# A change to a kernel

A Trainium2 kernel in Tile for eight cores. Each change is traced through the code before it is run; then its result is given, and at the end why.

## The inputs

From the reference program:

~~~python
kernel_name = 'mk_adj_resnorm_d2_adj_r2_dde396'
_drawn_inputs = setup_float32
def setup_float32(seed: int=0):
    np.random.seed(seed)
    _w = jnp.asarray
    def _rec_inputs():
        import jax
        import jax.numpy as jnp
        _gk = jax.random.key(0)
        x = -0.0005207 + 1.001 * jax.random.normal(jax.random.fold_in(_gk, 1), (8192, 128), jnp.float32)
        _a = jax.random.bernoulli(jax.random.fold_in(_gk, 2), 0.000488281, (8192, 8192))
        _a = jnp.logical_or(_a, jnp.eye(8192, dtype=bool))
        _af = _a.astype(jnp.float32)
        _af = _af * jax.random.uniform(jax.random.fold_in(_gk, 3), (8192, 8192), jnp.float32, 0.05, 1)
        adj = _af
        return (x, adj)
    x, adj = _rec_inputs()
    def _L0_gnn_setup():
        import jax, jax.numpy as jnp
        import numpy as np
        ALPHA = 0.1
        N, F = (8192, 128)
        key = jax.random.key(0)
        k1, k2, k3 = jax.random.split(key, 3)
        x = jax.random.normal(k1, (N, F), dtype=jnp.float32)
        adj = jax.random.uniform(k2, (N, N), dtype=jnp.float32)
        h = jax.random.normal(k3, (N, F), dtype=jnp.float32)
        return {'x': x, 'adj': adj, 'h': h}
    _L0_gnn_all = _L0_gnn_setup()
    _L0_gnn_in = {k: v for k, v in _L0_gnn_all.items() if k in ('h',)}
    del _L0_gnn_all
    def _L1_gnn_setup():
        import jax, jax.numpy as jnp
        import numpy as np
        N, IN_DIM, OUT_DIM = (4096, 128, 128)
        key = jax.random.key(0)
        k1, k2, k3, k4 = jax.random.split(key, 4)
        X = jax.random.normal(k1, (N, IN_DIM), dtype=jnp.float32)
        A = jax.random.uniform(k2, (N, N), dtype=jnp.float32)
        bound = 1.0 / np.sqrt(IN_DIM)
        W = jax.random.uniform(k3, (OUT_DIM, IN_DIM), minval=-bound, maxval=bound, dtype=jnp.float32)
        b = jax.random.uniform(k4, (OUT_DIM,), minval=-bound, maxval=bound, dtype=jnp.float32)
        return {'X': X, 'A': A, 'W': W, 'b': b}
    _L1_gnn_all = _L1_gnn_setup()
    _L1_gnn_in = {k: v for k, v in _L1_gnn_all.items() if k in ('W', 'b')}
    del _L1_gnn_all
    return {'x': x, 'adj': adj, 'L0_gnn_h': _L0_gnn_in['h'], 'L1_gnn_W': _L1_gnn_in['W'], 'L1_gnn_b': _L1_gnn_in['b']}
def setup_float32(seed=0):
    import zlib
    import numpy as np
    out = dict(_drawn_inputs(seed))
    spreads = {}
    factors = {}
    for name, (base, spread) in spreads.items():
        noise = np.random.default_rng([zlib.crc32(name.encode()), seed]).standard_normal(out[name].shape)
        drawn = base * np.exp(spread * noise) if base else spread * noise
        out[name] = jnp.asarray(drawn.astype(out[name].dtype))
    for name, factor in factors.items():
        out[name] = (out[name] * factor).astype(out[name].dtype)
    return out
def setup_inputs():
    return {k: jnp.asarray(v).astype(jnp.bfloat16) for k, v in setup_float32(0).items()}
~~~

## The kernel

This version passes the check below.

~~~python
import concourse.bass as bass
from concourse import mybir
from concourse.masks import make_identity
BF = mybir.dt.bfloat16
F32 = mybir.dt.float32
ACT = mybir.ActivationFunctionType
ALU = mybir.AluOpType
ENG = mybir.EngineType
NG = 8
XP = 130
def input_shard_spec():
    rows = (("core_a", "core_b", "hbm"), None)
    return {"adj": rows, "L0_gnn_h": rows}
def kernel(tc, ins, outs):
    nc = tc.nc
    x, adj, h = ins["x"], ins["adj"], ins["L0_gnn_h"]
    W, b = ins["L1_gnn_W"], ins["L1_gnn_b"]
    out = outs[0]
    pid = nc.gpsimd.partition_id()
    groups = [list(range(8))]
    with (
        tc.sbuf_pool(name="big", bufs=1) as big,
        tc.sbuf_pool(name="stage", bufs=5) as stp,
        tc.sbuf_pool(name="xst", bufs=3) as xst,
        tc.sbuf_pool(name="small", bufs=2) as sm,
        tc.psum_pool(name="ps1", bufs=2) as ps1,
        tc.psum_pool(name="pst", bufs=1) as pst,
        tc.psum_pool(name="ps2", bufs=1) as ps2,
    ):
        adjT = [[big.tile([128, 16, 4, 32, 2], BF, name=f"adjT{g}_{hf}") for hf in range(2)] for g in range(NG)]
        xa = big.tile([128, 8, 8, XP], BF, name="xa", tag="u")
        hs = big.tile([128, 8, 128], BF, name="hs")
        res = [big.tile([128, 128], F32, name=f"res{g}") for g in range(NG)]
        zsend = [big.tile([128, 128], BF, name=f"zs{g}") for g in range(NG)]
        zall = [big.tile([128, 8, 128], BF, name=f"zall{g}") for g in range(NG)]
        ofin = [big.tile([128, 128], BF, name=f"ofin{g}") for g in range(NG)]
        dinv = big.tile([128, NG], F32, name="dinv")
        ident = big.tile([128, 128], BF, name="ident")
        wT = big.tile([128, 128], BF, name="wT")
        bb = big.tile([128, 128], BF, name="bb")
        epsb = big.tile([128, 1], F32, name="epsb")
        oneb = big.tile([128, 1], F32, name="oneb")
        av = adj.rearrange("(t q g) (c a l) -> g t a q c l", t=4, q=32, g=8, c=8, a=4)
        xv = x.rearrange("(c P r) f -> c P r f", c=8, P=128)
        nc.vector.memset(xa[:, :, :, 128:129], 1.0)
        nc.vector.memset(epsb[:], 1e-5)
        nc.vector.memset(oneb[:], 1.0)
        for c in range(8):
            xs = xst.tile([128, 8, 128], BF, name="xs")
            nc.gpsimd.dma_start(out=xs[:], in_=xv[c])
            nc.scalar.copy(xa[:, c, :, 0:128], xs[:])
        nc.scalar.dma_start(out=hs[:], in_=h.rearrange("(P r) f -> P r f", P=128))
        make_identity(nc, ident[:])
        nc.gpsimd.dma_start(out=bb[:], in_=b[:].partition_broadcast(128))
        wsb = sm.tile([128, 128], BF, name="wsb")
        nc.gpsimd.dma_start(out=wsb[:], in_=W[:, :])
        nc.gpsimd.tensor_scalar(hs[:], hs[:], 0.1, 0.0, op0=ALU.mult, op1=ALU.add)
        pacc = [ps2.tile([128, 2, 128], F32, name=f"pacc{k}") for k in range(4)]
        def load(g):
            for t in range(4):
                st = stp.tile([128, 8, 256], BF, name="st")
                for a in range(4):
                    eng = nc.scalar if a == 3 or (a == 2 and t % 2 == 1) else nc.sync
                    eng.dma_start(out=st[32 * a : 32 * a + 32], in_=av[g, t, a])
                w = st[:].rearrange("P c l -> P (c l)").bitcast(F32).rearrange("P (c p b) -> P c b p", c=8, b=4)
                for hf in range(2):
                    d = adjT[g][hf][:].rearrange("P k t q o -> P (k t q o)").bitcast(F32)
                    d = d.rearrange("P (c b t q) -> P t c b q", c=4, b=4, t=4)
                    nc.vector.transpose(d[:, t], w[:, 4 * hf : 4 * hf + 4])
        def blk(g, c, r):
            return adjT[g][c // 4][:, (c % 4) * 4 + r // 2, :, :, r % 2].rearrange("P t q -> P (t q)")
        def pass1(g):
            p1 = ps1.tile([128, 132], F32, name="p1")
            for c in range(8):
                for r in range(8):
                    nc.tensor.matmul(p1[:, 0:129], blk(g, c, r), xa[:, c, r, 0:129],
                                     start=(c == 0 and r == 0), stop=(c == 7 and r == 7))
            return p1
        def ln1(g, p1):
            xh = sm.tile([128, 128], F32, name="xh")
            nc.gpsimd.tensor_tensor(
                xh[:], xa[:, bass.ds(pid, 1), g, 0:128].rearrange("P o f -> P (o f)"), hs[:, g, :], op=ALU.add)
            t1 = sm.tile([128, 128], F32, name="t1")
            nc.vector.scalar_tensor_tensor(t1[:], p1[:, 0:128], 0.9, xh[:], op0=ALU.mult, op1=ALU.add)
            sd = sm.tile([128, 2], F32, name="sd")
            st6 = sm.tile([128, 6], F32, name="st6")
            mv = sm.tile([128, 2], F32, name="mv")
            nc.scalar.activation(sd[:, 1:2], p1[:, 128:129], ACT.Sqrt, bias=oneb[:])
            nc.vector.bn_stats(st6[:], t1[:])
            nc.vector.bn_aggr(mv[:], st6[:])
            nc.scalar.activation(sd[:, 0:1], mv[:, 1:2], ACT.Sqrt, bias=epsb[:])
            rs = sm.tile([128, 2], F32, name="rs")
            nc.vector.reciprocal(rs[:], sd[:])
            y = sm.tile([128, 128], F32, name="y")
            nc.vector.tensor_scalar(y[:], t1[:], mv[:, 0:1], rs[:, 0:1], op0=ALU.subtract, op1=ALU.mult)
            z = sm.tile([128, 128], BF, name="z")
            nc.vector.tensor_scalar(z[:], y[:], rs[:, 1:2], None, op0=ALU.mult)
            nc.gpsimd.tensor_copy(dinv[:, g : g + 1], rs[:, 1:2])
            nc.gpsimd.tensor_tensor(res[g][:], y[:], bb[:], op=ALU.add)
            return z
        def zmm(g, z):
            pT = pst.tile([128, 128], BF, name="pT")
            nc.tensor.transpose(pT[:], z[:], ident[:])
            zT = sm.tile([128, 128], BF, name="zT")
            nc.scalar.copy(zT[:], pT[:])
            pz = pst.tile([128, 128], F32, name="pz")
            nc.tensor.matmul(pz[:], zT[:], wT[:], start=True, stop=True)
            nc.scalar.copy(zsend[g][:], pz[:])
            nc.vector.scalar_tensor_tensor(res[g][:], pz[:], dinv[:, g : g + 1], res[g][:], op0=ALU.mult, op1=ALU.add)
        def chunk(i, j, first, last):
            acc = pacc[i % 4][:, i // 4, :]
            for r in range(8):
                nc.tensor.matmul(acc, blk(i, r, j), zall[j][:, r, :],
                                 start=(first and r == 0 and i < 4), stop=(last and r == 7), skip_group_check=True)
        def fin(i):
            acc = pacc[i % 4][:, i // 4, :]
            t2 = sm.tile([128, 128], F32, name="t2")
            nc.vector.scalar_tensor_tensor(t2[:], acc, dinv[:, i : i + 1], res[i][:], op0=ALU.mult, op1=ALU.add)
            st6 = sm.tile([128, 6], F32, name="st6b")
            mv = sm.tile([128, 2], F32, name="mvb")
            nc.vector.bn_stats(st6[:], t2[:])
            nc.vector.bn_aggr(mv[:], st6[:])
            s2 = sm.tile([128, 1], F32, name="s2")
            nc.scalar.activation(s2[:], mv[:, 1:2], ACT.Sqrt, bias=epsb[:])
            r2 = sm.tile([128, 1], F32, name="r2")
            nc.vector.reciprocal(r2[:], s2[:])
            nc.vector.tensor_scalar(ofin[i][:], t2[:], mv[:, 0:1], r2[:], op0=ALU.subtract, op1=ALU.mult)
        done = set()
        cnt = [0] * NG
        def emit(i, j):
            done.add((i, j))
            cnt[i] += 1
            chunk(i, j, cnt[i] == 1, cnt[i] == NG)
        def fill(g, n):
            cand = [(i, j) for j in range(g) for i in range(g + 1) if (i, j) not in done]
            for i, j in cand[:n]:
                emit(i, j)
        order_pe = tc.manual_schedule(engines={ENG.PE})
        with order_pe:
            pw = pst.tile([128, 128], BF, name="pT")
            nc.tensor.transpose(pw[:], wsb[:], ident[:])
            nc.scalar.copy(wT[:], pw[:])
            with tc.collective(replica_groups=groups, shared_outs=[z[:] for z in zall], sems=NG) as cx:
                for g in range(NG):
                    load(g)
                    p1 = pass1(g)
                    z = ln1(g, p1)
                    fill(g, 5)
                    zmm(g, z)
                    inc = cx.remote_dma_broadcast_einops(
                        zall[g][:], zsend[g][:], remote_sem=cx.sems[g], repeat="R p f -> S p R f")
                    cx.wait_inc(cx.sems[g], inc, acquire=[zall[g][:]])
            oall = big.tile([128, NG, 8, 128], BF, name="oall", tag="u")
            with tc.collective(replica_groups=groups, shared_outs=[oall[:]], sems=NG) as cx:
                for i in range(NG):
                    for j in range(NG - 1):
                        if (i, j) not in done:
                            emit(i, j)
                    if i >= 3:
                        for k in range(i + 1):
                            if (k, NG - 1) not in done and cnt[k] == NG - 1:
                                emit(k, NG - 1)
                                fin(k)
                                inc = cx.remote_dma_broadcast_einops(
                                    oall[:, k], ofin[k][:], remote_sem=cx.sems[k], repeat="R p f -> S p R f")
                                cx.wait_inc(cx.sems[k], inc, acquire=[oall[:, k]])
                                nc.sync.dma_start(
                                    out=out.rearrange("(R P g) f -> g P R f", R=8, P=128)[k], in_=oall[:, k])
~~~

## The check

Each version is built for the chip and then run in the instruction-level simulator with its race detector on. The run must end, and the outputs must be finite and agree with the reference within bounds. A version can fail by a data race, a semaphore race, a deadlock, NaN or inf, wrong values, a read of memory that it has not written, or a refusal by the build. The simulator fills memory that was never written with NaN and refuses most reads of bytes that still belong to an earlier tile. Tile gives a tile its slot at its first write; tiles of one tag take their slots in the order in which the code first writes them, while other ready work may be reordered; a deadlock over slots is found when the kernel is built. The race detector takes semaphore waits and drains, with what follows from them, as order. Queue order serves between TensorE's matmuls and transposes, except in the row-tile case below; on another engine it does not order a compute instruction's write after an earlier compute instruction's read, whatever the distance. It also counts as data races, when nothing orders them, two engines on one PSUM bank and 32-partition quadrant, reads included; two matmuls from different row tiles of one tiling mode into one bank and quadrant; and two Pool instructions in which different Q7 cores both read or both write the same 16 partitions, the cores being counted from each operand's start partition. A wait on an engine's compute instruction covers its earlier compute instructions. Most reads of SBUF or PSUM bytes last written under another tensor's name are refused, padding included.

## Change 1, to the kernel above

~~~diff
--- before.py
+++ after.py
@@ -16,72 +16,80 @@
     x, adj, h = ins["x"], ins["adj"], ins["L0_gnn_h"]
     W, b = ins["L1_gnn_W"], ins["L1_gnn_b"]
     out = outs[0]
-    pid = nc.gpsimd.partition_id()
+    pid = nc.sync.partition_id()
     groups = [list(range(8))]
     with (
         tc.sbuf_pool(name="big", bufs=1) as big,
-        tc.sbuf_pool(name="stage", bufs=5) as stp,
-        tc.sbuf_pool(name="xst", bufs=3) as xst,
+        tc.sbuf_pool(name="stage", bufs=3) as stp,
+        tc.sbuf_pool(name="xst", bufs=2) as xst,
         tc.sbuf_pool(name="small", bufs=2) as sm,
         tc.psum_pool(name="ps1", bufs=2) as ps1,
         tc.psum_pool(name="pst", bufs=1) as pst,
         tc.psum_pool(name="ps2", bufs=1) as ps2,
     ):
-        adjT = [[big.tile([128, 16, 4, 32, 2], BF, name=f"adjT{g}_{hf}") for hf in range(2)] for g in range(NG)]
-        xa = big.tile([128, 8, 8, XP], BF, name="xa", tag="u")
-        hs = big.tile([128, 8, 128], BF, name="hs")
+        adjT = [big.tile([128, 32, 4, 32, 2], BF, name=f"adjT{g}") for g in range(NG)]
+        xa = big.tile([128, 64, XP], BF, name="xa", tag="u")
+        xo = big.tile([128, NG, 128], BF, name="xo")
+        ho = big.tile([128, NG, 128], BF, name="ho")
         res = [big.tile([128, 128], F32, name=f"res{g}") for g in range(NG)]
         zsend = [big.tile([128, 128], BF, name=f"zs{g}") for g in range(NG)]
         zall = [big.tile([128, 8, 128], BF, name=f"zall{g}") for g in range(NG)]
-        ofin = [big.tile([128, 128], BF, name=f"ofin{g}") for g in range(NG)]
+        ofin = [big.tile([128, 2, 128], BF, name=f"ofin{k}") for k in range(NG // 2)]
         dinv = big.tile([128, NG], F32, name="dinv")
         ident = big.tile([128, 128], BF, name="ident")
+        perm = big.tile([128, 128], BF, name="perm")
         wT = big.tile([128, 128], BF, name="wT")
         bb = big.tile([128, 128], BF, name="bb")
         epsb = big.tile([128, 1], F32, name="epsb")
         oneb = big.tile([128, 1], F32, name="oneb")
-        av = adj.rearrange("(t q g) (c a l) -> g t a q c l", t=4, q=32, g=8, c=8, a=4)
-        xv = x.rearrange("(c P r) f -> c P r f", c=8, P=128)
-        nc.vector.memset(xa[:, :, :, 128:129], 1.0)
+        av = adj.rearrange("(q t g) (a l) -> g a q t l", t=4, q=32, g=8, a=4)
+        xv = x.rearrange("(P s) f -> P s f", P=128)
+        nc.vector.memset(xa[:, :, 128:129], 1.0)
         nc.vector.memset(epsb[:], 1e-5)
         nc.vector.memset(oneb[:], 1.0)
         for c in range(8):
             xs = xst.tile([128, 8, 128], BF, name="xs")
-            nc.gpsimd.dma_start(out=xs[:], in_=xv[c])
-            nc.scalar.copy(xa[:, c, :, 0:128], xs[:])
-        nc.scalar.dma_start(out=hs[:], in_=h.rearrange("(P r) f -> P r f", P=128))
+            nc.gpsimd.dma_start(out=xs[:], in_=xv[:, 8 * c : 8 * c + 8])
+            nc.scalar.copy(xa[:, 8 * c : 8 * c + 8, 0:128], xs[:])
         make_identity(nc, ident[:])
         nc.gpsimd.dma_start(out=bb[:], in_=b[:].partition_broadcast(128))
         wsb = sm.tile([128, 128], BF, name="wsb")
         nc.gpsimd.dma_start(out=wsb[:], in_=W[:, :])
-        nc.gpsimd.tensor_scalar(hs[:], hs[:], 0.1, 0.0, op0=ALU.mult, op1=ALU.add)
+        nc.gpsimd.tensor_copy(
+            perm[:].rearrange("P (t p hh) -> P p hh t", t=4, hh=2),
+            ident[:].rearrange("P (p hh t) -> P p hh t", t=4, hh=2),
+        )
         pacc = [ps2.tile([128, 2, 128], F32, name=f"pacc{k}") for k in range(4)]
-        def load(g):
+        def load(g, tp):
+            st = stp.tile([128, 2, 2048], BF, name="st")
+            for a in range(4):
+                nc.sync.dma_start(out=st[32 * a : 32 * a + 32], in_=av[g, a][:, 2 * tp : 2 * tp + 2])
+            return st
+        def flip(g, tp, st):
+            w = st[:].rearrange("P t l -> P (t l)").bitcast(F32).rearrange("P (t p k) -> P t k p", t=2, k=32)
+            d = adjT[g][:].rearrange("P k t q o -> P (k t q o)").bitcast(F32).rearrange("P (k t q) -> P t k q", t=4, q=32)
+            for hf in range(2):
+                nc.vector.transpose(d[:, 2 * tp : 2 * tp + 2, 16 * hf : 16 * hf + 16], w[:, :, 16 * hf : 16 * hf + 16])
+        def blk(g, s):
+            return adjT[g][:, s // 2, :, :, s % 2].rearrange("P t q -> P (t q)")
+        def own_rows():
             for t in range(4):
-                st = stp.tile([128, 8, 256], BF, name="st")
-                for a in range(4):
-                    eng = nc.scalar if a == 3 or (a == 2 and t % 2 == 1) else nc.sync
-                    eng.dma_start(out=st[32 * a : 32 * a + 32], in_=av[g, t, a])
-                w = st[:].rearrange("P c l -> P (c l)").bitcast(F32).rearrange("P (c p b) -> P c b p", c=8, b=4)
-                for hf in range(2):
-                    d = adjT[g][hf][:].rearrange("P k t q o -> P (k t q o)").bitcast(F32)
-                    d = d.rearrange("P (c b t q) -> P t c b q", c=4, b=4, t=4)
-                    nc.vector.transpose(d[:, t], w[:, 4 * hf : 4 * hf + 4])
-        def blk(g, c, r):
-            return adjT[g][c // 4][:, (c % 4) * 4 + r // 2, :, :, r % 2].rearrange("P t q -> P (t q)")
+                nc.sync.dma_start(
+                    out=xo[32 * t : 32 * t + 32],
+                    in_=x[bass.ds(pid * 1024, 1024), :].rearrange("(q t g) f -> t q g f", t=4, g=8)[t])
+                nc.sync.dma_start(
+                    out=ho[32 * t : 32 * t + 32], in_=h.rearrange("(q t g) f -> t q g f", t=4, g=8)[t])
+            for g in range(NG):
+                nc.gpsimd.tensor_scalar(res[g][:], ho[:, g], 0.1, 0.0, op0=ALU.mult, op1=ALU.add)
+                nc.gpsimd.tensor_tensor(res[g][:], res[g][:], xo[:, g], op=ALU.add)
         def pass1(g):
             p1 = ps1.tile([128, 132], F32, name="p1")
-            for c in range(8):
-                for r in range(8):
-                    nc.tensor.matmul(p1[:, 0:129], blk(g, c, r), xa[:, c, r, 0:129],
-                                     start=(c == 0 and r == 0), stop=(c == 7 and r == 7))
+            for s in range(64):
+                nc.tensor.matmul(p1[:, 0:129], blk(g, s), xa[:, s, 0:129], start=(s == 0), stop=(s == 63))
             return p1
         def ln1(g, p1):
-            xh = sm.tile([128, 128], F32, name="xh")
-            nc.gpsimd.tensor_tensor(
-                xh[:], xa[:, bass.ds(pid, 1), g, 0:128].rearrange("P o f -> P (o f)"), hs[:, g, :], op=ALU.add)
             t1 = sm.tile([128, 128], F32, name="t1")
-            nc.vector.scalar_tensor_tensor(t1[:], p1[:, 0:128], 0.9, xh[:], op0=ALU.mult, op1=ALU.add)
+            nc.vector.scalar_tensor_tensor(t1[:], p1[:, 0:128], 0.9, res[g][:], op0=ALU.mult, op1=ALU.add)
             sd = sm.tile([128, 2], F32, name="sd")
             st6 = sm.tile([128, 6], F32, name="st6")
             mv = sm.tile([128, 2], F32, name="mv")
@@ -94,7 +102,7 @@
             y = sm.tile([128, 128], F32, name="y")
             nc.vector.tensor_scalar(y[:], t1[:], mv[:, 0:1], rs[:, 0:1], op0=ALU.subtract, op1=ALU.mult)
             z = sm.tile([128, 128], BF, name="z")
-            nc.vector.tensor_scalar(z[:], y[:], rs[:, 1:2], None, op0=ALU.mult)
+            nc.scalar.activation(z[:], y[:], ACT.Copy, scale=rs[:, 1:2])
             nc.gpsimd.tensor_copy(dinv[:, g : g + 1], rs[:, 1:2])
             nc.gpsimd.tensor_tensor(res[g][:], y[:], bb[:], op=ALU.add)
             return z
@@ -102,16 +110,23 @@
             pT = pst.tile([128, 128], BF, name="pT")
             nc.tensor.transpose(pT[:], z[:], ident[:])
             zT = sm.tile([128, 128], BF, name="zT")
-            nc.scalar.copy(zT[:], pT[:])
+            nc.scalar.copy(zT[:].rearrange("P (p hh t) -> P t p hh", t=4, hh=2),
+                           pT[:].rearrange("P (t p hh) -> P t p hh", t=4, hh=2))
             pz = pst.tile([128, 128], F32, name="pz")
             nc.tensor.matmul(pz[:], zT[:], wT[:], start=True, stop=True)
             nc.scalar.copy(zsend[g][:], pz[:])
-            nc.vector.scalar_tensor_tensor(res[g][:], pz[:], dinv[:, g : g + 1], res[g][:], op0=ALU.mult, op1=ALU.add)
-        def chunk(i, j, first, last):
+        cnt = [0] * NG
+        done = set()
+        def emit(i, j):
             acc = pacc[i % 4][:, i // 4, :]
-            for r in range(8):
-                nc.tensor.matmul(acc, blk(i, r, j), zall[j][:, r, :],
-                                 start=(first and r == 0 and i < 4), stop=(last and r == 7), skip_group_check=True)
+            done.add((i, j))
+            cnt[i] += 1
+            if cnt[i] == NG:
+                nc.tensor.matmul(acc, perm[:], zsend[i][:], start=False, stop=False, skip_group_check=True)
+            for u in range(8):
+                nc.tensor.matmul(acc, blk(i, 8 * u + j), zall[j][:, u, :],
+                                 start=(cnt[i] == 1 and i < 4 and u == 0), stop=(cnt[i] == NG and u == 7),
+                                 skip_group_check=True)
         def fin(i):
             acc = pacc[i % 4][:, i // 4, :]
             t2 = sm.tile([128, 128], F32, name="t2")
@@ -124,34 +139,37 @@
             nc.scalar.activation(s2[:], mv[:, 1:2], ACT.Sqrt, bias=epsb[:])
             r2 = sm.tile([128, 1], F32, name="r2")
             nc.vector.reciprocal(r2[:], s2[:])
-            nc.vector.tensor_scalar(ofin[i][:], t2[:], mv[:, 0:1], r2[:], op0=ALU.subtract, op1=ALU.mult)
-        done = set()
-        cnt = [0] * NG
-        def emit(i, j):
-            done.add((i, j))
-            cnt[i] += 1
-            chunk(i, j, cnt[i] == 1, cnt[i] == NG)
+            nc.vector.tensor_scalar(ofin[i // 2][:, i % 2], t2[:], mv[:, 0:1], r2[:], op0=ALU.subtract, op1=ALU.mult)
         def fill(g, n):
             cand = [(i, j) for j in range(g) for i in range(g + 1) if (i, j) not in done]
             for i, j in cand[:n]:
                 emit(i, j)
-        order_pe = tc.manual_schedule(engines={ENG.PE})
-        with order_pe:
+        with tc.manual_schedule(engines={ENG.PE, ENG.DVE, ENG.SP}):
             pw = pst.tile([128, 128], BF, name="pT")
             nc.tensor.transpose(pw[:], wsb[:], ident[:])
             nc.scalar.copy(wT[:], pw[:])
             with tc.collective(replica_groups=groups, shared_outs=[z[:] for z in zall], sems=NG) as cx:
+                for tp in range(2):
+                    flip(0, tp, load(0, tp))
+                own_rows()
                 for g in range(NG):
-                    load(g)
                     p1 = pass1(g)
+                    if g + 1 < NG:
+                        flip(g + 1, 0, load(g + 1, 0))
+                        st = load(g + 1, 1)
+                        if g >= 3:
+                            flip(g + 1, 1, st)
                     z = ln1(g, p1)
+                    if g + 1 < NG and g < 3:
+                        flip(g + 1, 1, st)
                     fill(g, 5)
                     zmm(g, z)
                     inc = cx.remote_dma_broadcast_einops(
-                        zall[g][:], zsend[g][:], remote_sem=cx.sems[g], repeat="R p f -> S p R f")
+                        zall[g][:], zsend[g][:], remote_sem=cx.sems[g], repeat="R (p u) f -> S (R p) u f", sizes={"u": 8})
                     cx.wait_inc(cx.sems[g], inc, acquire=[zall[g][:]])
-            oall = big.tile([128, NG, 8, 128], BF, name="oall", tag="u")
-            with tc.collective(replica_groups=groups, shared_outs=[oall[:]], sems=NG) as cx:
+            oall = big.tile([128, NG // 2, 8, 2, 128], BF, name="oall", tag="u")
+            ov = out.rearrange("(R q t k g) f -> k t q R (g f)", R=8, t=4, k=4, g=2)
+            with tc.collective(replica_groups=groups, shared_outs=[oall[:]], sems=NG // 2) as cx:
                 for i in range(NG):
                     for j in range(NG - 1):
                         if (i, j) not in done:
@@ -161,8 +179,11 @@
                             if (k, NG - 1) not in done and cnt[k] == NG - 1:
                                 emit(k, NG - 1)
                                 fin(k)
-                                inc = cx.remote_dma_broadcast_einops(
-                                    oall[:, k], ofin[k][:], remote_sem=cx.sems[k], repeat="R p f -> S p R f")
-                                cx.wait_inc(cx.sems[k], inc, acquire=[oall[:, k]])
-                                nc.sync.dma_start(
-                                    out=out.rearrange("(R P g) f -> g P R f", R=8, P=128)[k], in_=oall[:, k])
+                                if k % 2 == 1:
+                                    e = k // 2
+                                    inc = cx.remote_dma_broadcast_einops(
+                                        oall[:, e], ofin[e][:], remote_sem=cx.sems[e], repeat="R p g f -> S p R g f")
+                                    cx.wait_inc(cx.sems[e], inc, acquire=[oall[:, e]])
+                                    for t in range(4):
+                                        nc.sync.dma_start(
+                                            out=ov[e, t], in_=oall[32 * t : 32 * t + 32, e].rearrange("q R g f -> q R (g f)"))
~~~

### Trace

1. The diff in order.
 - `pid` moves from `nc.gpsimd` to `nc.sync`. Stage bufs go 5→3 with 8 KiB tiles, and xst bufs 3→2.
 - `adjT` becomes one tile per g; `xa` becomes [128,64,130].
 - `hs` is replaced by `xo` and `ho`; `perm` is new; `ofin` pairs two groups.
 - `av` and `xv` get new row and column orders. `load`/`flip` are split; `blk` indexes by s.
 - `own_rows` fills `xo`, `ho` and a first `res`. `ln1` reads `res[g]`, and `z` moves to ScalarE.
 - `zmm` permutes columns in `zT` and loses its last DVE add; `emit` gains a `perm` matmul.
 - PE, DVE and SP are now ordered manually.
 - The `zall` broadcast has a new pattern; `oall` uses four sends, four semaphores and a new store.

2. Adjacency layout. A local row is 32q+8t+g and a column is 2048a+l. `st[32a+q, t', l]` holds t=2tp+t'. As F32 words, `(t p k)` with k=32 gives word 32p+k, so l=64p+2k+o. The 32×32 transpose puts p on partition 32a+p and q along the free axis. The column is then 64·(32a+p)+(2k+o), that is 64P+s with s=2k+o. `xv` uses `(P s)`, so row 64P+s. First s=0: `adjT[:,0,:,:,0]`. Middle s=33: k=16, o=1. Last s=63: k=31, o=1. Contraction in `pass1` matches `xa[:, s]`. `d` is indexed `(k t q)`, the stored order, and the two `hf` halves cover k 0..15 and 16..31. Every byte of `adjT[g]` is written by tp=0 and 1.

3. Output rows of `pass1`: `blk` gives column m=32t+q, meaning row 32q+8t+g. `own_rows` writes `xo[32t+q, g]` from row pid·1024+32q+8t+g, and `ho` likewise from the sharded 1024-row h. All 128 partitions are covered by t=0..3. `pid` is an SP value and its only use is in `nc.sync.dma_start`, so engine and register agree. Then `res[g]` = 0.1·ho + xo, and `ln1` adds 0.9·p1. This is the old sum, in F32.

4. Does the later overwrite of `res[g]` lose anything? DVE reads `res[g]` into `t1`; Pool then writes `y+bb`, which depends on `t1` through `y`. The write is after the read by data flow. The Pool pair in `own_rows` stays on full partitions, so every core touches its own 16.

5. `z` by `activation(Copy, scale=rs[:,1:2])`: the Trainium skill's ScalarE page allows a per-partition [128,1] scale pointer. The value is y·rs, as before.

6. Permutation. `zT` column `(p hh t)` = 8p+4hh+t receives `pT` column `(t p hh)` = 32t+2p+hh. With q=2p+hh, column 4q+t gets 32t+q. So `pz` and `zsend[g]` row n=4q+t is local node 8n+g. ScalarE reads PSUM bf16 contiguously and writes SBUF with strides, which is legal.

7. Broadcast `"R (p u) f -> S (R p) u f"`, u=8: n=8p+u goes to partition 16R+p, slot u. The node is 1024R+64p+8u+g = 64(16R+p)+8u+g, so s=8u+g. `emit` multiplies `blk(i, 8u+j)` with `zall[j][:, u]`: j=0,u=0 gives s=0; j=3,u=4 gives 35; j=7,u=7 gives 63. Indices agree. Source order p,u,f is the plain partition order of `zsend`. The DMA page warns that an SBUF pattern stepping partitions in a later dimension mis-addresses; a source kept as [128,128] avoids that, but how the einops helper forms the pattern is not printed. This remains a small risk.

8. Self term. `perm` column 32t+2p+hh copies `ident` column 8p+4hh+t, so perm[4q+t, 32t+q]=1. The matmul delivers `zsend[4q+t]` to m=32t+q. `fin` multiplies acc by `dinv`, so the removed `pz*dinv` addition is restored, with only bf16 rounding added. `perm` and `ident` are written before the `with`, under their own names.

9. Could the `perm` matmul or a start break accumulation? Each `pacc` tile is one bank holding i and i+4. `fill`: g=1 emits (0,0),(1,0); g=2 emits (2,0),(0,1),(1,1),(2,1); g=3 starts with (3,0); g=4 starts with (4,0). So the start of i<4 always precedes i+4 in its bank, with PE order manual. Row i+4 first finds clear bits, overwrites and then adds. `perm` comes only at cnt=8, never first, with start=False; bits are set by then, so it adds. Its stop=False is followed by the u=7 stop.

10. Deadlock under manual DVE and SP order. Stage tile number n=2g+tp needs the flip of tile n−3. `load(g+1,1)`, n=2g+3, needs `flip(g,0)`; `load(g+2,0)`, n=2g+4, needs `flip(g,1)`. Both precede on DVE. For g<3 DVE order is flip(g+1,0), `ln1(g)`, flip(g+1,1); `ln1(g)` waits on `pass1(g)`, whose flips are older. For g≥3 flip(g+1,1) comes first and needs only an SP load. PE reaches `zmm(g)` after `fill`, which needs `zall[j<g]`; those sends are earlier on every core. At g=7 no load follows. No cycle appears.

11. Final phase. At i=3 rows 0..3 have seven chunks, so k=0,1,2,3 run in order; then 4,5,6,7. Sends happen at k=1,3,5,7 with e=0..3, each after both `fin` halves wrote `ofin[e]`. Four semaphores serve four sends, one each. `oall[32t+q,e,R,g,f]` goes to row 1024R+32q+8t+2e+g by `ov`, and group i=2e+g matches. `oall` shares tag "u" with `xa`, whose last reader is `pass1(7)`; `ln1` no longer reads `xa`. The collective still names `oall` in `shared_outs`.

12. Space in bytes per partition. big: 131072 + 16640 + 4096 (xo, ho) + 4096 + 2048 + 16384 + 2048 + 1024 + 96 = 177504. Stage 24576 and xst 4096 give 206176. small: 2304 for the large tags plus eight padded 32-byte tags, 2560, doubled 5120. Total 211296 against about 208 KiB; about 1,500 remain. The old sum was 207968. It fits, narrowly, if nothing unseen takes more. PSUM stays at 2+2+4=8 banks.

13. Remaining data races: `acc` in `fin` against PE on the other half of its bank is one tile, so Tile orders it. `p1` read by DVE and ScalarE is likewise one tile.

14. Weighing: all index chains close and the slot order is acyclic. The riskiest new access is the `zall` write at partition 16R+p; `blk(i, 8u+j)` against `zall[j][:, u, :]` closes its arithmetic. What remains is the helper's handling of that pattern and the narrow space margin. The forecast is a pass.

Verdict before the run: it passes the check (chance of passing: 77 in 100).

### Result

The version passed the check.

## Why change 1 passed

A near version read memory that it had not written, or went out of bounds:

~~~text
concourse.bass_interp.WorkerFailure: Worker process crashed during simulation: 1 (exit code 1), 2 (exit code 1), 3 (exit code 1), 4 (exit code 1), 6 (exit code 1), 8 (exit code 1)
Worker 1 raised RuntimeError: Attempt to read data for sbuf tensor zs1_137 (id: 26) accessed memory that's uninitialized
(The other workers' errors are in this exception's `raised`, and on stderr.)
~~~

From that version to this one:

~~~diff
--- before.py
+++ after.py
@@ -120,11 +120,12 @@
         def emit(i, j):
             acc = pacc[i % 4][:, i // 4, :]
-            if cnt[i] == 0:
-                nc.tensor.matmul(acc, perm[:], zsend[i][:], start=(i < 4), stop=False, skip_group_check=True)
             done.add((i, j))
             cnt[i] += 1
+            if cnt[i] == NG:
+                nc.tensor.matmul(acc, perm[:], zsend[i][:], start=False, stop=False, skip_group_check=True)
             for u in range(8):
                 nc.tensor.matmul(acc, blk(i, 8 * u + j), zall[j][:, u, :],
-                                 start=False, stop=(cnt[i] == NG and u == 7), skip_group_check=True)
+                                 start=(cnt[i] == 1 and i < 4 and u == 0), stop=(cnt[i] == NG and u == 7),
+                                 skip_group_check=True)
         def fin(i):
             acc = pacc[i % 4][:, i // 4, :]
~~~

The easiest place to break was the new self term, which makes PE read `zsend[i]`, a tile that only `zmm(i, z)` writes. `fill(g, 5)` runs before `zmm(g, z)` and draws rows from `range(g + 1)`, so it reaches row g itself: at g=1 the candidates are (0,0) and (1,0).

In the near version the `perm` matmul was issued at `cnt[i] == 0`, so emit(1,0) read `zsend[1]` before any write; the message names `zs1_137` as uninitialized.

Here `if cnt[i] == NG:` delays the read to a row's eighth chunk. Before the loop over g ends, chunks use j below 7, so no row exceeds seven. The eighth is `emit(k, NG - 1)`, after every `zmm`. The rule that refuses the early read comes from the check and the message.

Moving the matmul also moved the bank's start: `start=(cnt[i] == 1 and i < 4 and u == 0)` now sits on the row's first chunk. Each `pacc` bank holds i and i+4, and row i starts before row i+4, so nothing clears a partial sum. The Trainium skill's PSUM page says a matmul without `first_mm` overwrites where the bit is clear and adds where it is set, so the late `perm` matmul adds.

The trace in hindsight. The forecast was right. Step 9 decided the accumulation, but asked only whether the `perm` matmul or a start could break the sum ("`perm` comes only at cnt=8, never first"); no step asked whether `zsend[i]` was written before PE read it, the near version's fault. Step 10's "PE reaches `zmm(g)` after `fill`, which needs `zall[j<g]`; those sends are earlier" is true for `zall`; its gap is omitting `zsend`. Steps 7 and 12 rested on unseen helper and allocator behaviour; the pass settles both for the build and simulator, not for a chip.

To carry over. When a matmul that reads a per-group tile joins an accumulation that is filled early, find that matmul's first call for each group and check that the tile's writer precedes it in the code, then recheck which matmul carries the bank's start.
